# A change to a kernel

A Trainium2 kernel in Tile for eight cores. Each change is traced through the code before it is run; then its result is given, and at the end why.

## The inputs

From the reference program:

~~~python
kernel_name = 'mk_seq_postln_d1_jaxref_r8_bb4353'
~~~

The reference program's inputs, by name, type and shape, before any split over the cores:

~~~text
L0_attn_x: bfloat16 [2, 1024, 256]
L0_attn_Wq: bfloat16 [256, 2048]
L0_attn_Wk: bfloat16 [256, 512]
L0_attn_Wv: bfloat16 [256, 512]
L0_attn_Wo: bfloat16 [2048, 256]
L0_attn_head_scale: bfloat16 [1, 16, 1, 1]
L0_ffn_gamma: bfloat16 [256]
L0_ffn_beta: bfloat16 [256]
L0_ffn_mu: bfloat16 [256, 16, 128]
L0_ffn_scale: bfloat16 [1]
L0_ffn_W1: bfloat16 [16, 256, 64]
L0_ffn_b1: bfloat16 [16, 64]
L0_ffn_W2: bfloat16 [16, 64, 256]
L0_ffn_b2: bfloat16 [16, 256]
~~~

## The kernel

This version passes the check below.

~~~python
import contextlib
import math
import ml_dtypes
import numpy as np
from concourse import bass, mybir
from concourse.kernels.custom_comms.operand import DstId, remote_transfer
from concourse.libnrt import (
    TRN2_NUM_CORES_PER_NODE,
    PhysicalAddress,
    get_dma_mask_from_physical,
    logical_to_physical_core_id,
)
BF = mybir.dt.bfloat16
F32 = mybir.dt.float32
I32 = mybir.dt.int32
AF = mybir.ActivationFunctionType
ALU = mybir.AluOpType
AX = mybir.AxisListType
NODE = TRN2_NUM_CORES_PER_NODE
ARMS = 4 * NODE
LN_EPS = 1e-5
L2_EPS = 1e-12
GROUPS = [list(range(8))]
HEADS = ("core_b", "hbm")
def input_shard_spec():
    return {
        "L0_attn_x": ("core_a", None, None),
        "L0_attn_Wq": (None, HEADS),
        "L0_attn_Wk": (None, HEADS),
        "L0_attn_Wv": (None, HEADS),
        "L0_attn_Wo": (HEADS, None),
        "L0_attn_head_scale": (None, HEADS, None, None),
        "L0_ffn_mu": (None, HEADS, None),
        "L0_ffn_W1": (HEADS, None, None),
        "L0_ffn_b1": (HEADS, None),
        "L0_ffn_W2": (HEADS, None, None),
        "L0_ffn_b2": (HEADS, None),
    }
def _phys(node_parity):
    return [logical_to_physical_core_id(l, node_parity, trn_type="TRN2") for l in range(NODE)]
def _engines(src, dst, taken, count):
    free = get_dma_mask_from_physical(src, dst) & ~taken
    mine = [e for e in range(16) if free >> e & 1][:count]
    assert len(mine) == count
    return sum(1 << e for e in mine)
def group_send(tc, cc, sem, src_of, dst_of, own=None, local=None):
    for arm in tc.SwitchCoreId([mybir.EngineType.Pool], n=ARMS):
        phys = _phys(arm.node_id_4 & 1)
        lg = arm.logical % NODE
        me, taken, transfers = lg % 4, 0, []
        for r in range(4):
            if r == me:
                continue
            pd = phys[lg - me + r]
            mask = _engines(phys[lg], pd, taken, 4)
            taken |= mask
            pa = PhysicalAddress.from_phys(pd)
            transfers.append(
                remote_transfer(
                    dst_ids=[DstId(rid=pa.rid, pnc=pa.pnc)],
                    dma_engine_mask=mask,
                    remote_sem=sem.sem,
                    src=src_of(r),
                    dst=dst_of((me - r) % 4),
                )
            )
        cc.remote_dma_fused(transfers, local_sem=local)
        if own is not None:
            own(me)
GOT = 12
SAFE_SCORE = 60.0
SAFE_LOGIT = 40.0
def root_send(tc, cc, sem, src, dst_of, acquire, local=None):
    for arm in tc.SwitchCoreId([mybir.EngineType.Pool], n=ARMS):
        phys = _phys(arm.node_id_4 & 1)
        lg = arm.logical % NODE
        me = lg % 8
        pd = phys[lg - me]
        pa = PhysicalAddress.from_phys(pd)
        cc.remote_dma_fused(
            [
                remote_transfer(
                    dst_ids=[DstId(rid=pa.rid, pnc=pa.pnc)],
                    dma_engine_mask=_engines(phys[lg], pd, 0, 8),
                    remote_sem=sem.sem,
                    src=src,
                    dst=dst_of(me),
                )
            ],
            local_sem=local,
        )
        if me == 0:
            cc.wait_inc(sem, 64, acquire=[acquire])
def kernel(tc, ins, outs):
    nc = tc.nc
    N, D, DH, H = 1024, 256, 128, 4
    SCALE = 1.0 / math.sqrt(DH)
    x = ins["L0_attn_x"][:, :, :].flatten_outer_dims()
    out = outs[0][:, :, :].flatten_outer_dims()
    half = DH // 2
    inv_freq = 1.0 / 10000.0 ** (np.arange(0, DH, 2, dtype=np.float64) / DH)
    ang = np.arange(N, dtype=np.float64)[None, :] * inv_freq[:, None]
    ang = np.concatenate([ang[:, :512], ang[:, 512:]], axis=0)
    cs_np = np.stack([np.cos(ang), np.sin(ang)], axis=1)
    cs_d = nc.inline_tensor(cs_np.astype(ml_dtypes.bfloat16), name="rope_cs")
    with contextlib.ExitStack() as es:
        es.enter_context(
            tc.manual_schedule(
                engines={
                    mybir.EngineType.PE,
                    mybir.EngineType.Activation,
                    mybir.EngineType.DVE,
                    mybir.EngineType.Pool,
                    mybir.EngineType.SP,
                }
            )
        )
        cst = es.enter_context(tc.sbuf_pool(name="cst", bufs=1))
        wk = es.enter_context(tc.sbuf_pool(name="wk", bufs=2))
        big = es.enter_context(tc.psum_pool(name="big", bufs=2))
        sm = es.enter_context(tc.psum_pool(name="sm", bufs=4))
        V, A, G, PE = nc.vector, nc.scalar, nc.gpsimd, nc.tensor
        def mm(o, l, r, start=True, stop=True):
            PE.matmul(o, l, r, start=start, stop=stop)
        rsv = [cst.tile([128, 3, D], BF, name=f"rsv{c}") for c in range(2)]
        rso0 = [cst.tile([128, D], BF, name=f"own{c}") for c in range(2)]
        rxl = [cst.tile([128, 3, 257], F32, name=f"rxl{c}") for c in range(2)]
        rmu = cst.tile([128, 3, 2, 512], BF, name="rmu")
        rso = [cst.tile([128, 3, 2, D], BF, name=f"rso{q}") for q in range(2)]
        fin = cst.tile([128, 8, 2, D // 2], F32, name="fin")
        xs = cst.tile([128, 8, D], BF, name="xs")
        wq = cst.tile([128, 2, 512], BF, name="wq")
        wkk = cst.tile([128, 2, DH], BF, name="wkk")
        wv = cst.tile([128, 2, DH], BF, name="wv")
        csk = cst.tile([128, 2, 512], BF, name="csk")
        mus = cst.tile([128, 2, 512], BF, name="mus")
        xo = cst.tile([128, 2, D], BF, name="xo")
        wo = cst.tile([128, H, D], BF, name="wo")
        hs = cst.tile([128, H], BF, name="hs")
        gam = cst.tile([128, D], BF, name="gam")
        bet = cst.tile([128, D], BF, name="bet")
        scl = cst.tile([128, 1], BF, name="scl")
        w1 = cst.tile([128, 2, 4, 64], BF, name="w1")
        w2 = cst.tile([128, 2, D], BF, name="w2")
        b1 = cst.tile([128, 2], BF, name="b1")
        b2 = cst.tile([1, 4, D], BF, name="b2")
        xv = x.rearrange("(t p) d -> p t d", p=128)
        ld = nc.sync.dma_start
        ld(out=xs[:, 0:4, :], in_=xv[:, 0:4, :])
        A.dma_start(out=wkk[:], in_=ins["L0_attn_Wk"][:, :].rearrange("(k p) m -> p k m", p=128))
        ld(out=xs[:, 4:8, :], in_=xv[:, 4:8, :])
        A.dma_start(out=csk[:], in_=cs_d[:, :, :])
        A.dma_start(out=wq[:], in_=ins["L0_attn_Wq"][:, :].rearrange("(k p) m -> p k m", p=128))
        ld(out=wv[:], in_=ins["L0_attn_Wv"][:, :].rearrange("(k p) m -> p k m", p=128))
        ld(out=mus[:], in_=ins["L0_ffn_mu"][:, :, :].rearrange("(k p) e s -> p k (e s)", p=128))
        ld(out=scl[:], in_=ins["L0_ffn_scale"][:].partition_broadcast(128))
        ld(out=hs[:], in_=ins["L0_attn_head_scale"][:, :, :, :].rearrange("a h b c -> (a b c h)").partition_broadcast(128))
        ld(out=wo[:], in_=ins["L0_attn_Wo"][:, :].rearrange("(h p) m -> p h m", p=128))
        rank4 = nc.sync.partition_id() % 4
        for c in range(2):
            ld(out=xo[:, c, :], in_=x[bass.ds(rank4 * 128 + c * 512, 128), :])
        ld(out=gam[:], in_=ins["L0_ffn_gamma"][:].partition_broadcast(128))
        ld(out=bet[:], in_=ins["L0_ffn_beta"][:].partition_broadcast(128))
        for k in range(2):
            ld(out=w1[:, k], in_=ins["L0_ffn_W1"][:, k * 128 : (k + 1) * 128, :].rearrange("e p h -> p e h"))
        for q in range(2):
            ld(out=w2[:, q, :], in_=ins["L0_ffn_W2"][2 * q : 2 * q + 2, :, :].rearrange("e h d -> (e h) d"))
            ld(out=b1[:, q : q + 1], in_=ins["L0_ffn_b1"][2 * q : 2 * q + 2, :].rearrange("e h -> (e h)").unsqueeze(1))
        ld(out=b2[:], in_=ins["L0_ffn_b2"][:, :].unsqueeze(0))
        ones = cst.tile([128, 256], BF, name="ones")
        V.memset(ones[:], 1.0)
        idt = cst.tile([128, 128], BF, name="idt")
        G.affine_select(idt[:], ones[:, 0:128], pattern=[[1, 128]], base=0, channel_multiplier=-1, compare_op=ALU.is_equal, fill=0.0)
        onesf = cst.tile([128, 128], F32, name="onesf")
        V.memset(onesf[:], 1.0)
        idf = cst.tile([128, 128], F32, name="idf")
        G.affine_select(idf[:], onesf[:], pattern=[[1, 128]], base=0, channel_multiplier=-1, compare_op=ALU.is_equal, fill=0.0)
        mh = cst.tile([128, 8], F32, name="mh")
        V.memset(mh[:], -0.5)
        lnc = cst.tile([128, 2, 2], F32, name="lnc")
        V.memset(lnc[:, 0, 0:1], 1.0 + LN_EPS)
        V.memset(lnc[:, 0, 1:2], 1.0)
        V.memset(lnc[:, 1, 0:1], LN_EPS * LN_EPS)
        V.memset(lnc[:, 1, 1:2], LN_EPS)
        v = cst.tile([128, 8, 129], BF, name="v")
        V.memset(v[:, :, 128:129], 1.0)
        G.memset(fin[:], 0.0)
        oslow = cst.tile([128, H, N // 2], F32, name="oslow")
        G.memset(oslow[:], 0.0)
        oslow = oslow[:].rearrange("p h n -> p (h n)").bitcast(BF).rearrange("p (h n) -> p h n", h=H)
        blk2 = cst.tile([128, 2], BF, name="blk2")
        V.memset(blk2[:], 0.0)
        V.memset(blk2[0:64, 0:1], 1.0)
        V.memset(blk2[64:128, 1:2], 1.0)
        P = {(c, p): cst.tile([128, 4 * c + 4, 2, 512], BF, name=f"P{c}{p}") for c in range(2) for p in range(2)}
        slow_l = P[0, 0][:].rearrange("p j a i -> p (j a i)").bitcast(F32)
        slow_p = P[0, 1][:, 0:2].rearrange("p j a i -> p (j a i)")
        slow_t = P[0, 1][:, 2].rearrange("p a (n t) -> p (a n) t", t=128)
        slow_s = cst.tile([128, 4], F32, name="slow_s")
        finb = fin[:].rearrange("p r c d -> p (r c d)").bitcast(BF).rearrange("p (r c d) -> p r c d", r=8, c=2)
        cc = es.enter_context(
            tc.collective(
                replica_groups=GROUPS,
                shared_outs=[*[t[:] for t in rsv], *[t[:] for t in rxl], rmu[:], *[t[:] for t in rso], fin[:]],
                sems=12,
            )
        )
        S_RS, S_XL, S_MU, S_SO, S_FIN = (0, 1), (2, 3), 4, (5, 8), (6, 7)
        S_LOC = (9, 10, 11)
        def warm(ps, n):
            for _ in range(n):
                mm(ps[:, 0:256], ones[:, 0:128], ones[:])
        xT = cst.tile([128, 2, N], BF, name="xT")
        wp = sm.tile([128, 512], F32, name="wp", tag="m")
        warm(wp, 13)
        for q in range(4):
            pt = sm.tile([128, 2, 256], BF, name="pt", tag="m")
            for t in range(2):
                for k in range(2):
                    PE.transpose(pt[:, k, t * 128 : (t + 1) * 128], xs[:, 2 * q + t, k * 128 : (k + 1) * 128], idt[:])
            dst = xT[:, :, q * 256 : (q + 1) * 256]
            if q % 2:
                A.activation(dst, pt[:], AF.Copy)
            else:
                V.tensor_copy(dst, pt[:])
        csq = [cst.tile([128, 2, 512], BF, name=f"csq{c}") for c in range(2)]
        for hh in range(2):
            V.tensor_copy(csq[1][64 * hh : 64 * hh + 64], csk[64:128])
        wqd = cst.tile([128, 2, 2, 2, 2, 64], BF, name="wqd")
        for k in range(2):
            src = wq[:, k].rearrange("p (q a z d) -> p q a z d", q=2, a=2, z=2)
            for z in range(2):
                V.tensor_copy(wqd[:, k, 0, z], src[:, 0, :, z, :])
        for hh in range(2):
            G.tensor_copy(csq[0][64 * hh : 64 * hh + 64], csk[0:64])
        for k in range(2):
            src = wq[:, k].rearrange("p (q a z d) -> p q a z d", q=2, a=2, z=2)
            for z in range(2):
                G.tensor_copy(wqd[:, k, 1, z], src[:, 1, :, z, :])
        qrt = cst.tile([128, 2, 2, N], BF, name="qr")
        qr = [qrt[:, p] for p in range(2)]
        kc = cst.tile([128, 2, 512], BF, name="kc")
        kd = cst.tile([128, 2, 512], BF, name="kd")
        def rope(e, cs, dst, pool=False):
            t = wk.tile([128, 2, 512], BF, name="t")
            u = wk.tile([128, 2, 512], BF, name="u")
            V.tensor_tensor(out=t[:], in0=e[:], in1=cs[:, 0, :].unsqueeze(1).to_broadcast([128, 2, 512]), op=ALU.mult)
            if pool:
                for z in (1, 0):
                    G.tensor_tensor(out=u[:, z], in0=e[:, z], in1=cs[:, 1, :], op=ALU.mult)
            else:
                V.tensor_tensor(out=u[:], in0=e[:], in1=cs[:, 1, :].unsqueeze(1).to_broadcast([128, 2, 512]), op=ALU.mult)
            V.tensor_tensor(out=dst[:, 0], in0=t[:, 0, :], in1=u[:, 1, :], op=ALU.subtract)
            V.tensor_tensor(out=dst[:, 1], in0=t[:, 1, :], in1=u[:, 0, :], op=ALU.add)
        def q_proj(p, c):
            e = wk.tile([128, 2, 512], BF, name="e", bufs=4)
            if c == 1:
                ps = big.tile([128, 2, 512], F32, name="ps", tag="b")
                pss = [ps[:, z, :] for z in range(2)]
            else:
                pss = [sm.tile([128, 512], F32, name="pq", tag="m")[:] for z in range(2)]
            for z in range(2):
                for k in range(2):
                    mm(pss[z], wqd[:, k, p, z].rearrange("p a d -> p (a d)"), xT[:, k, c * 512 : c * 512 + 512], start=k == 0, stop=k == 1)
                if c == 0:
                    A.activation(e[:, z, :], pss[z], AF.Copy)
            if c == 1:
                A.activation(e[:], ps[:], AF.Copy)
            return e
        def q_rope(p, c, e):
            rope(e, csq[c], qr[p][:, :, c * 512 : c * 512 + 512], pool=(p, c) == (0, 1))
        def v_proj(q):
            pv = sm.tile([128, 4, 128], F32, name="pv", tag="m")
            for t in range(4):
                for k in range(2):
                    j = 4 * q + t
                    mm(pv[:, t, :], xT[:, k, j * 128 : (j + 1) * 128], wv[:, k, :], start=k == 0, stop=k == 1)
            A.activation(v[:, 4 * q : 4 * q + 4, 0:128], pv[:], AF.Copy)
        psk = big.tile([128, 2, 512], F32, name="ps", tag="b")
        for z in range(2):
            for k in range(2):
                for c in range(2):
                    mm(psk[64 * c : 64 * c + 64, z, :], wkk[:, k, z * 64 : z * 64 + 64], xT[:, k, c * 512 : c * 512 + 512], start=k == 0, stop=k == 1)
        ke = wk.tile([128, 2, 512], BF, name="ke", bufs=1)
        kt = wk.tile([128, 2, 512], BF, name="t")
        ku = wk.tile([128, 2, 512], BF, name="u")
        for z in range(2):
            A.activation(ke[:, z], psk[:, z], AF.Copy)
            V.tensor_tensor(out=kt[:, z], in0=ke[:, z], in1=csk[:, 0, :], op=ALU.mult)
            V.tensor_tensor(out=ku[:, z], in0=ke[:, z], in1=csk[:, 1, :], op=ALU.mult)
        e01 = q_proj(0, 1)
        e11 = q_proj(1, 1)
        v_proj(0)
        e00 = q_proj(0, 0)
        v_proj(1)
        e10 = q_proj(1, 0)
        V.tensor_tensor(out=kc[:, 0], in0=kt[:, 0], in1=ku[:, 1], op=ALU.subtract)
        V.tensor_tensor(out=kc[:, 1], in0=kt[:, 1], in1=ku[:, 0], op=ALU.add)
        V.tensor_copy(kd[64:128], kc[0:64])
        q_rope(0, 1, e01)
        G.tensor_copy(kd[0:64], kc[64:128])
        sqs = {}
        def square(name, e, eng):
            sqs[name] = P[1, 1][:, len(sqs)]
            eng.tensor_tensor(out=sqs[name], in0=e[:], in1=e[:], op=ALU.mult)
        square("k", ke, V)
        square("e11", e11, G)
        q_rope(1, 1, e11)
        square("e01", e01, V)
        square("e00", e00, V)
        square("e10", e10, V)
        oT = cst.tile([128, H, N], BF, name="oT")
        prt = [cst.tile([128, 4, D], BF, name=f"prt{c}") for c in range(2)]
        def scores(c, p, j):
            off = max(0, j * 128 - c * 512)
            ps = big.tile([128, 2, 512], F32, name="ps", tag="b")
            jc, jj = j // 4, (j % 4) * 128
            for z in range(2):
                for a in range(2):
                    r = slice(64 * a, 64 * a + 64)
                    kt = kc if a == jc else kd
                    mm(ps[:, a, off:512], kt[r, z, jj : jj + 128], qr[p][r, z, c * 512 + off : c * 512 + 512], start=z == 0, stop=z == 1)
            A.activation(P[c, p][:, j, :, off:512], ps[:, :, off:512], AF.Exp, scale=SCALE)
            if j >= 4 * c:
                blk = P[c, p][:, j, :, off : off + 128]
                G.affine_select(blk, blk, pattern=[[0, 2], [1, 128]], base=0, channel_multiplier=-1, compare_op=ALU.is_ge, fill=0.0)
        class Av:
            def __init__(self, c, p, ib):
                self.c, self.p, self.ib = c, p, ib
                self.po = sm.tile([128, 2, 129], F32, name="po", tag="m")
            def half(self, a):
                c, ib = self.c, self.ib
                last = 4 * c + ib
                for j in range(last + 1):
                    mm(self.po[:, a, :], P[c, self.p][:, j, a, ib * 128 : (ib + 1) * 128], v[:, j, :], start=j == 0, stop=j == last)
                return self
            def norm(self):
                rz = wk.tile([128, 2], F32, name="rz")
                V.reciprocal(rz[:].unsqueeze(2), self.po[:, :, 128:129])
                on = wk.tile([128, 2, 128], BF, name="on", bufs=6)
                V.tensor_tensor(out=on[:], in0=self.po[:, :, 0:128], in1=rz[:].unsqueeze(2).to_broadcast([128, 2, 128]), op=ALU.mult)
                return on
        def av_mm(c, p, ib):
            return Av(c, p, ib).half(0).half(1)
        def av(c, p, ib):
            return av_mm(c, p, ib).norm()
        def otr(c, p, i2, ons):
            pt = sm.tile([128, 2, 256], BF, name="pt", tag="m")
            for ii in range(2):
                for a in range(2):
                    PE.transpose(pt[:, a, ii * 128 : (ii + 1) * 128], ons[ii][:, a, :], idt[:])
            n0 = c * 512 + i2 * 256
            dst = oT[:, 2 * p : 2 * p + 2, n0 : n0 + 256]
            V.tensor_tensor(out=dst, in0=pt[:], in1=oslow[:, 2 * p : 2 * p + 2, n0 : n0 + 256], op=ALU.add)
        def wo_mm(c, i2):
            pw = sm.tile([128, 2, D], F32, name="pw", tag="m")
            for ii in range(2):
                n0 = c * 512 + (2 * i2 + ii) * 128
                for h in range(H):
                    mm(pw[:, ii, :], oT[:, h, n0 : n0 + 128], wos[:, h, :], start=h == 0, stop=h == H - 1)
            return pw
        def send_rs(c):
            group_send(
                tc,
                cc,
                cc.sems[S_RS[c]],
                lambda r: prt[c][:, r, :],
                lambda k: rsv[c][:, k - 1, :],
                own=lambda me: G.tensor_copy(rso0[c][:], prt[c][:, me, :]),
                local=cc.sems[S_LOC[1]] if c == 0 else None,
            )
            cc.wait_inc(cc.sems[S_RS[c]], GOT, acquire=[rsv[c][:]])
        y = cst.tile([128, 2, D], F32, name="y")
        xnT = cst.tile([128, 2, 2, 128], BF, name="xnT")
        snd = [cst.tile([128, 257], F32, name=f"snd{c}") for c in range(2)]
        class Norm:
            def __init__(self, c):
                self.c = c
                self.sb = snd[c][:].bitcast(BF)
                self.xl = self.sb[:, 0:256]
                self.rn = snd[c][:, 256:257]
            def alloc(self):
                self.z = sm.tile([128, D], F32, name="z", tag="m")
            def stats(self):
                c, z = self.c, self.z
                mm(z[:], idt[:], xo[:, c, :], stop=False)
                mm(z[:], idt[:], rso0[c][:], start=False, stop=False)
                for r in range(3):
                    mm(z[:], idt[:], rsv[c][:, r, :], start=False, stop=r == 2)
                st = wk.tile([128, 6], F32, name="st")
                self.mv = mv = wk.tile([128, 2], F32, name="mv")
                V.bn_stats(st[:], z[:])
                V.bn_aggr(mv[:], st[:])
                vv = wk.tile([128, 2], F32, name="vv")
                self.rr = rr = wk.tile([128, 2], F32, name="rr")
                V.scalar_tensor_tensor(out=vv[:], in0=lnc[:, 0], scalar=mv[:, 1:2], in1=lnc[:, 1], op0=ALU.mult, op1=ALU.add)
                G.tensor_tensor(out=rr[:], in0=vv[:], in1=mh[:, 0:2], op=ALU.pow)
                self.tg = wk.tile([128, D], F32, name="tg")
                V.scalar_tensor_tensor(out=self.tg[:], in0=z[:], scalar=mv[:, 0:1], in1=gam[:], op0=ALU.subtract, op1=ALU.mult)
            def rows(self):
                V.scalar_tensor_tensor(out=self.xl, in0=self.tg[:], scalar=self.rr[:, 0:1], in1=bet[:], op0=ALU.mult, op1=ALU.add)
                sq = wk.tile([128, D], BF, name="sq")
                ss = wk.tile([128, 1], F32, name="ss")
                V.scalar_tensor_tensor(out=sq[:], in0=self.xl, scalar=1.0, in1=self.xl, op0=ALU.mult, op1=ALU.mult, accum_out=ss[:])
                V.tensor_scalar(out=ss[:], in0=ss[:], scalar1=L2_EPS * L2_EPS, scalar2=None, op0=ALU.max)
                G.tensor_tensor(out=self.rn, in0=ss[:], in1=mh[:, 0:1], op=ALU.pow)
            def flip(self):
                pt = sm.tile([128, 2, 128], BF, name="pt", tag="m")
                for k in range(2):
                    PE.transpose(pt[:, k, :], self.sb[:, k * 128 : (k + 1) * 128], idt[:])
                V.tensor_copy(self.sb[:, 256:512], pt[:].rearrange("p k n -> p (k n)"))
            def send(self):
                c = self.c
                group_send(tc, cc, cc.sems[S_XL[c]], lambda r: snd[c][:], lambda k: rxl[c][:, k - 1, :])
                cc.wait_inc(cc.sems[S_XL[c]], GOT, acquire=[rxl[c][:]])
            def rest(self):
                V.tensor_scalar(out=y[:, self.c, :], in0=self.z[:], scalar1=self.mv[:, 0:1], scalar2=self.rr[:, 1:2], op0=ALU.subtract, op1=ALU.mult)
                self.xn = wk.tile([128, D], BF, name="xn")
                V.tensor_scalar(out=self.xn[:], in0=self.xl, scalar1=self.rn, scalar2=None, op0=ALU.mult)
            def flip_xn(self):
                pt = sm.tile([128, 2, 128], BF, name="pt", tag="m")
                for k in range(2):
                    PE.transpose(pt[:, k, :], self.xn[:, k * 128 : (k + 1) * 128], idt[:])
                V.tensor_copy(xnT[:, :, self.c, :], pt[:])
        ET = cst.tile([128, 16, 2, 128], BF, name="ET")
        zn = cst.tile([128, 2], F32, name="zn")
        def combine_logits(c, s):
            pl = sm.tile([128, 4, 128], F32, name="pl", tag="m")
            for e in range(4):
                for k in range(2):
                    mm(pl[:, e, :], (rmu[:, s - 1] if s else mun[:])[:, k, e * 128 : (e + 1) * 128], xnT[:, k, c, :], start=k == 0, stop=k == 1)
            A.activation(ET[:, 4 * s : 4 * s + 4, c, :], pl[:], AF.Exp)
        def combine_norm(c):
            pz = sm.tile([128, 1], F32, name="pz", tag="m")
            for s in range(16):
                mm(pz[:], ET[:, s, c, :], ones[:, 0:1], start=s == 0, stop=s == 15)
            V.reciprocal(zn[:, c : c + 1], pz[:])
        mun = cst.tile([128, 2, 512], BF, name="mun")
        wos = cst.tile([128, H, D], BF, name="wos")
        msq = wk.tile([128, 2, 512], BF, name="msq", bufs=1)
        rs = wk.tile([128, 4], F32, name="rs")
        rsh = wk.tile([128, 2, 4], BF, name="rsh")
        for j in range(4):
            scores(1, 0, j)
        pq = sm.tile([128, 5, 4, 2], F32, name="pq", tag="m")
        for n, name in enumerate(("k", "e11", "e01", "e00", "e10")):
            for b in range(4):
                for z in range(2):
                    mm(pq[:, n, b, :], sqs[name][:, z, b * 128 : (b + 1) * 128], blk2[:], start=z == 0, stop=z == 1)
        mxs = cst.tile([128, 2], F32, name="mxs")
        pqf = pq[:].rearrange("p n b a -> p (n b a)")
        V.tensor_reduce(out=mxs[:, 0:1], in_=pqf[:, 0:8], axis=AX.X, op=ALU.max)
        V.tensor_reduce(out=mxs[:, 1:2], in_=pqf[:, 8:40], axis=AX.X, op=ALU.max)
        mxr = cst.tile([1, 2], F32, name="mxr")
        G.tensor_reduce(out=mxr[:], in_=mxs[:], axis=AX.C, op=ALU.max)
        bnd = cst.tile([1, 2], F32, name="bnd")
        V.tensor_tensor(out=bnd[:, 0:1], in0=mxr[:, 0:1], in1=mxr[:, 1:2], op=ALU.mult)
        V.tensor_tensor(out=bnd[:, 1:2], in0=scl[0:1], in1=scl[0:1], op=ALU.mult)
        safe = cst.tile([1, 2], I32, name="safe")
        V.tensor_scalar(out=safe[:, 0:1], in0=bnd[:, 0:1], scalar1=(SAFE_SCORE / SCALE) ** 2, scalar2=None, op0=ALU.is_le)
        V.tensor_scalar(out=safe[:, 1:2], in0=bnd[:, 1:2], scalar1=SAFE_LOGIT**2, scalar2=None, op0=ALU.is_le)
        scores(1, 0, 4)
        G.tensor_tensor(out=msq[:], in0=mus[:], in1=mus[:], op=ALU.mult)
        scores(1, 0, 5)
        pn = sm.tile([128, 4], F32, name="pn", tag="m")
        for s in range(4):
            for k in range(2):
                mm(pn[:, s : s + 1], msq[:, k, s * 128 : (s + 1) * 128], ones[:, 0:1], start=k == 0, stop=k == 1)
        nrm = wk.tile([128, 4], F32, name="nrm")
        V.tensor_scalar(out=nrm[:], in0=pn[:], scalar1=L2_EPS * L2_EPS, scalar2=None, op0=ALU.max)
        G.tensor_tensor(out=rs[:], in0=nrm[:], in1=mh[:, 0:4], op=ALU.pow)
        scores(1, 0, 6)
        scores(1, 0, 7)
        scores(1, 1, 0)
        scores(1, 1, 1)
        engines = [mybir.EngineType.PE, mybir.EngineType.Activation, mybir.EngineType.DVE, mybir.EngineType.Pool, mybir.EngineType.SP]
        def load_flag(n):
            return nc.values_load(safe[0:1, n : n + 1], engines=engines, min_val=0, max_val=1, skip_runtime_bounds_check_because="a comparison gives 0 or 1")
        safe_scores = load_flag(0)
        def shifted_exp(dst, src, z_out):
            nm = slow_s[:, 0:1]
            V.tensor_reduce(out=nm, in_=src, axis=AX.X, op=ALU.max)
            V.tensor_scalar(out=nm, in0=nm, scalar1=-1.0, scalar2=None, op0=ALU.mult)
            A.activation(dst, src, AF.Exp, bias=nm, accum_out=z_out)
        with tc.If(safe_scores < 1):
            mask = P[1, 0][:, 0:2].rearrange("p j a i -> p (j a i)")[:, 0:1920]
            V.memset(mask, 0.0)
            G.affine_select(mask, mask, pattern=[[-1, 1920]], base=896, channel_multiplier=1, compare_op=ALU.is_ge, fill=-3.0e38)
            qb = P[0, 1][:, 3].rearrange("p a i -> p (a i)")[:, 0:512].rearrange("p (q z t) -> p q z t", q=2, z=2)
            with tc.For_i(0, N, 128) as i0:
                V.tensor_copy(qb, qrt[:, :, :, bass.ds(i0, 128)])
                for h in range(H):
                    p, a = divmod(h, 2)
                    r = slice(64 * a, 64 * a + 64)
                    ps = big.tile([128, 2, 512], F32, name="ps", tag="b")
                    for jc in range(2):
                        for z in range(2):
                            mm(ps[:, jc, :], qb[r, p, z, :], (kc if a == jc else kd)[r, z, :], start=z == 0, stop=z == 1)
                    L = slow_l[:, 0:N]
                    V.scalar_tensor_tensor(out=L, in0=ps[:].rearrange("p c j -> p (c j)"), scalar=SCALE, in1=mask[:, bass.ds(896 - i0, N)], op0=ALU.mult, op1=ALU.add)
                    shifted_exp(slow_p[:, 0:N], L, slow_s[:, 1:2])
                    V.reciprocal(slow_s[:, 2:3], slow_s[:, 1:2])
                    V.tensor_scalar(out=slow_p[:, 0:N], in0=slow_p[:, 0:N], scalar1=slow_s[:, 2:3], scalar2=None, op0=ALU.mult)
                    for j in range(8):
                        pt = sm.tile([128, 128], BF, name="pt", tag="m")
                        PE.transpose(pt[:], slow_p[:, j * 128 : (j + 1) * 128], idt[:])
                        V.tensor_copy(slow_t[:, j, :], pt[:])
                    po = sm.tile([128, 128], F32, name="po", tag="m")
                    for j in range(8):
                        mm(po[:], v[:, j, 0:128], slow_t[:, j, :], start=j == 0, stop=j == 7)
                    V.tensor_copy(oslow[:, h, bass.ds(i0, 128)], po[:])
            V.memset(v[:, :, 0:128], 0.0)
            V.memset(qrt[:], 0.0)
            V.memset(P[1, 0][:], 1.0)
            V.memset(P[1, 1][:, 0:2], 1.0)
        h0 = Av(1, 0, 0).half(0)
        scores(1, 1, 2)
        h0.half(1)
        ons = [h0.norm()]
        V.tensor_tensor(out=rs[:], in0=rs[:], in1=scl[:].to_broadcast([128, 4]), op=ALU.mult)
        V.tensor_copy(rsh[:, 0], rs[:])
        V.tensor_tensor(out=rsh[:, 1], in0=rs[:], in1=rsh[:, 0], op=ALU.subtract)
        h1 = Av(1, 0, 1).half(0)
        scores(1, 1, 3)
        h1.half(1)
        ons.append(h1.norm())
        prs = sm.tile([128, 512], F32, name="prs", tag="m")
        for s in range(4):
            for l in range(2):
                mm(prs[:, s * 128 : (s + 1) * 128], rsh[:, l, s : s + 1].to_broadcast([128, 128]), idt[:], start=l == 0, stop=l == 1)
        V.tensor_tensor(out=mun[:], in0=mus[:], in1=prs[:].unsqueeze(1).to_broadcast([128, 2, 512]), op=ALU.mult)
        group_send(tc, cc, cc.sems[S_MU], lambda r: mun[:], lambda k: rmu[:, k - 1])
        cc.wait_inc(cc.sems[S_MU], GOT, acquire=[rmu[:]])
        q_rope(0, 0, e00)
        scores(1, 1, 4)
        h2 = Av(1, 0, 2).half(0)
        scores(1, 1, 5)
        h2.half(1)
        ons.append(h2.norm())
        V.tensor_tensor(out=wos[:], in0=wo[:], in1=hs[:].unsqueeze(2).to_broadcast([128, H, D]), op=ALU.mult)
        scores(1, 1, 6)
        h3 = Av(1, 0, 3).half(0)
        scores(1, 1, 7)
        h3.half(1)
        ons.append(h3.norm())
        q_rope(1, 0, e10)
        otr(1, 0, 0, ons[0:2])
        scores(0, 0, 0)
        otr(1, 0, 1, ons[2:4])
        ons = [av(1, 1, 0)]
        scores(0, 0, 1)
        ons.append(av(1, 1, 1))
        scores(0, 0, 2)
        ons.append(av(1, 1, 2))
        otr(1, 1, 0, ons[0:2])
        scores(0, 0, 3)
        ons.append(av(1, 1, 3))
        pw = wo_mm(1, 0)
        A.activation(prt[1][:, 0:2, :], pw[:], AF.Copy)
        otr(1, 1, 1, ons[2:4])
        scores(0, 1, 0)
        pw = wo_mm(1, 1)
        A.activation(prt[1][:, 2:4, :], pw[:], AF.Copy)
        send_rs(1)
        nB, nA = Norm(1), Norm(0)
        scores(0, 1, 1)
        ons = [av(0, 0, 0), av(0, 0, 1)]
        scores(0, 1, 2)
        ons.append(av(0, 0, 2))
        otr(0, 0, 0, ons[0:2])
        ons.append(av(0, 0, 3))
        scores(0, 1, 3)
        ons1 = [av(0, 1, 0)]
        otr(0, 0, 1, ons[2:4])
        nB.alloc()
        nB.stats()
        ons1.append(av(0, 1, 1))
        ons1.append(av(0, 1, 2))
        otr(0, 1, 0, ons1[0:2])
        ons1.append(av(0, 1, 3))
        pw0 = wo_mm(0, 0)
        otr(0, 1, 1, ons1[2:4])
        A.activation(prt[0][:, 0:2, :], pw0[:], AF.Copy)
        pw1 = wo_mm(0, 1)
        A.activation(prt[0][:, 2:4, :], pw1[:], AF.Copy)
        nB.rows()
        send_rs(0)
        nB.flip()
        nB.send()
        nB.rest()
        nB.flip_xn()
        si = big.tile([128, 2, 512], F32, name="si", tag="b")
        pzs = sm.tile([128, 4], F32, name="pzs", tag="m")
        def rows_of(c, r):
            return rxl[c][:, r - 1, :] if r else snd[c][:]
        def dispatch_logits(c, r):
            row = rows_of(c, r).bitcast(BF)
            pl = sm.tile([128, 512], F32, name="pl", tag="m")
            for k in range(2):
                mm(pl[:], row[:, 256 + 128 * k : 384 + 128 * k], mun[:, k, :], start=k == 0, stop=k == 1)
            E = wk.tile([128, 512], BF, name="E", bufs=4)
            A.activation(E[:], pl[:], AF.Exp, scale=rows_of(c, r)[:, 256:257])
            return E
        def dispatch_sum(c, r, E, first, last):
            row = rows_of(c, r).bitcast(BF)
            for ex in range(4):
                mm(pzs[:, ex : ex + 1], E[:, ex * 128 : (ex + 1) * 128], ones[:, 0:1], start=first and ex == 0, stop=last and ex == 3)
            for k in range(2):
                mm(si[:, k, :], row[:, k * 128 : (k + 1) * 128], E[:], start=first, stop=last)
        def combine_slots(c, slots, of, first, last):
            for n, (s, rhs) in enumerate(zip(slots, of)):
                mm(pcs[c][:], ET[:, s, c, :], rhs, start=first and n == 0, stop=last and n == len(slots) - 1)
        combine_logits(1, 0)
        combine_logits(1, 1)
        safe_logits = load_flag(1)
        nA.alloc()
        nA.stats()
        combine_logits(1, 2)
        combine_logits(1, 3)
        E0 = dispatch_logits(1, 0)
        nA.rows()
        nA.flip()
        nA.send()
        nA.rest()
        E1 = dispatch_logits(1, 1)
        dispatch_sum(1, 0, E0, True, False)
        combine_norm(1)
        E2 = dispatch_logits(1, 2)
        dispatch_sum(1, 1, E1, False, False)
        E3 = dispatch_logits(1, 3)
        dispatch_sum(1, 2, E2, False, False)
        nA.flip_xn()
        E0 = dispatch_logits(0, 0)
        dispatch_sum(1, 3, E3, False, False)
        b1f = cst.tile([128, 2], F32, name="b1f")
        V.tensor_copy(b1f[:], b1[:])
        dispatch_sum(0, 0, E0, False, False)
        E1, E2, E3 = [dispatch_logits(0, r) for r in (1, 2, 3)]
        dispatch_sum(0, 1, E1, False, False)
        dispatch_sum(0, 2, E2, False, False)
        dispatch_sum(0, 3, E3, False, True)
        dmy = cst.tile([128, 2], F32, name="dmy")
        A.activation(dmy[:], b1f[:], AF.Gelu)
        sT = cst.tile([128, 2, 512], BF, name="sT")
        rz4 = cst.tile([128, 4], F32, name="rz4")
        rzh = cst.tile([128, 2, 4], BF, name="rzh")
        rzs = cst.tile([128, 2, 128], F32, name="rzs")
        hn = cst.tile([128, 2, 128], F32, name="hn")
        hT = cst.tile([128, 2, 128], BF, name="hT")
        so = cst.tile([128, 2, 2, D], BF, name="so")
        V.reciprocal(rz4[:], pzs[:])
        V.tensor_copy(rzh[:, 0], rz4[:])
        V.tensor_tensor(out=rzh[:, 1], in0=rz4[:], in1=rzh[:, 0], op=ALU.subtract)
        V.tensor_copy(sT[:, :, 0:256], si[:, :, 0:256])
        prz = sm.tile([128, 2, 128], F32, name="prz", tag="m")
        for q in range(2):
            for l in range(2):
                for e in range(2):
                    ex = 2 * q + e
                    mm(prz[64 * e : 64 * e + 64, q, :], rzh[:, l, ex : ex + 1].to_broadcast([128, 64]), idt[:], start=l == 0, stop=l == 1)
        A.activation(rzs[:], prz[:], AF.Copy)
        A.activation(sT[:, :, 256:512], si[:, :, 256:512], AF.Copy)
        with tc.If(safe_logits < 1):
            blocks = [(c, r) for c in (1, 0) for r in range(4)]
            LT = slow_l[:, 0:1024].rearrange("p (n t) -> p n t", n=8)
            with tc.For_i(0, 512, 128) as s0:
                for n, (c, r) in enumerate(blocks):
                    row = rows_of(c, r).bitcast(BF)
                    pl = sm.tile([128, 128], F32, name="pl", tag="m")
                    for k in range(2):
                        mm(pl[:], row[:, 256 + 128 * k : 384 + 128 * k], mun[:, k, bass.ds(s0, 128)], start=k == 0, stop=k == 1)
                    ls = slow_l[:, 1024:1152]
                    V.tensor_scalar(out=ls, in0=pl[:], scalar1=rows_of(c, r)[:, 256:257], scalar2=None, op0=ALU.mult)
                    pt = sm.tile([128, 128], F32, name="pt", tag="m")
                    PE.transpose(pt[:], ls, idf[:])
                    V.tensor_copy(LT[:, n, :], pt[:])
                shifted_exp(slow_p[:, 0:1024], slow_l[:, 0:1024], slow_s[:, 1:2])
                V.reciprocal(slow_s[:, 2:3], slow_s[:, 1:2])
                V.tensor_scalar(out=slow_p[:, 0:1024], in0=slow_p[:, 0:1024], scalar1=slow_s[:, 2:3], scalar2=None, op0=ALU.mult)
                for n in range(8):
                    pt = sm.tile([128, 128], BF, name="pt", tag="m")
                    PE.transpose(pt[:], slow_p[:, n * 128 : (n + 1) * 128], idt[:])
                    V.tensor_copy(slow_t[:, n, :], pt[:])
                for k in range(2):
                    po = sm.tile([128, 128], F32, name="po", tag="m")
                    for n, (c, r) in enumerate(blocks):
                        mm(po[:], rows_of(c, r).bitcast(BF)[:, k * 128 : (k + 1) * 128], slow_t[:, n, :], start=n == 0, stop=n == 7)
                    V.tensor_copy(sT[:, k, bass.ds(s0, 128)], po[:])
            V.memset(rzs[:], 1.0)
            A.activation(dmy[:], b1f[:], AF.Gelu)
        psos = []
        def b2_row(q):
            pso = big.tile([128, 2, 512], F32, name="pso", tag="b")
            psos.append(pso)
            for e in range(2):
                mm(pso[:, e, 0:D], ones[0:1, 0:128], b2[0:1, 2 * q + e, :], stop=False)
        b2_row(0)
        for q in range(2):
            ph = sm.tile([128, 128], F32, name="ph", tag="m")
            for k in range(2):
                for e in range(2):
                    ex = 2 * q + e
                    mm(ph[64 * e : 64 * e + 64, :], w1[:, k, ex, :], sT[:, k, ex * 128 : (ex + 1) * 128], start=k == 0, stop=k == 1)
            V.tensor_tensor(out=hn[:, q], in0=ph[:], in1=rzs[:, q], op=ALU.mult)
            A.activation(hT[:, q, :], hn[:, q, :], AF.Gelu, bias=b1f[:, q : q + 1])
        b2_row(1)
        for q in range(2):
            pso = psos[q]
            for e in range(2):
                mm(pso[:, e, 0:D], hT[64 * e : 64 * e + 64, q, :], w2[64 * e : 64 * e + 64, q, :], start=False)
            if q == 0:
                V.tensor_copy(so[:, q], pso[:, :, 0:D])
            else:
                A.activation(so[:, q], pso[:, :, 0:D], AF.Copy)
            group_send(tc, cc, cc.sems[S_SO[q]], lambda r: so[:, q], lambda k: rso[q][:, k - 1], local=cc.sems[S_LOC[0]] if q == 0 else None)
            cc.wait_inc(cc.sems[S_SO[q]], GOT, acquire=[rso[q][:]])
        for s in range(4):
            combine_logits(0, s)
        own = [so[:, ex // 2, ex % 2, :] for ex in range(4)]
        combine_norm(0)
        with tc.If(safe_logits < 1):
            for c in (1, 0):
                for s in range(4):
                    pl = sm.tile([128, 512], F32, name="pl", tag="m")
                    for k in range(2):
                        mm(pl[:], xnT[:, k, c, :], (rmu[:, s - 1] if s else mun[:])[:, k, :], start=k == 0, stop=k == 1)
                    V.tensor_copy(slow_l[:, s * 512 : (s + 1) * 512], pl[:])
                shifted_exp(slow_p, slow_l, slow_s[:, 1:2])
                V.reciprocal(zn[:, c : c + 1], slow_s[:, 1:2])
                for s in range(16):
                    pt = sm.tile([128, 128], BF, name="pt", tag="m")
                    PE.transpose(pt[:], slow_p[:, s * 128 : (s + 1) * 128], idt[:])
                    V.tensor_copy(ET[:, s, c, :], pt[:])
        pcs = {c: sm.tile([128, D], F32, name="pc", tag="m") for c in (1, 0)}
        combine_slots(1, range(4), own, True, False)
        combine_slots(0, range(4), own, True, False)
        for c in (1, 0):
            for q in range(2):
                slots = [4 + 4 * r + 2 * q + e for r in range(3) for e in range(2)]
                combine_slots(c, slots, [rso[q][:, r, e, :] for r in range(3) for e in range(2)], False, q == 1)
        o, mv, vv, rr, res = {}, {}, {}, {}, {}
        for c in (1, 0):
            o[c] = wk.tile([128, D], F32, name=f"o{c}")
            V.scalar_tensor_tensor(out=o[c][:], in0=pcs[c][:], scalar=zn[:, c : c + 1], in1=y[:, c, :], op0=ALU.mult, op1=ALU.add)
            st = wk.tile([128, 6], F32, name="st")
            mv[c] = wk.tile([128, 2], F32, name=f"mv{c}")
            V.bn_stats(st[:], o[c][:])
            V.bn_aggr(mv[c][:], st[:])
            vv[c] = wk.tile([128, 1], F32, name=f"vv{c}")
            rr[c] = wk.tile([128, 1], F32, name=f"rr{c}")
            V.tensor_scalar(out=vv[c][:], in0=mv[c][:, 1:2], scalar1=LN_EPS, scalar2=None, op0=ALU.add)
            G.tensor_tensor(out=rr[c][:], in0=vv[c][:], in1=mh[:, 0:1], op=ALU.pow)
        for c in (1, 0):
            res[c] = cst.tile([128, D], BF, name=f"res{c}")
            V.tensor_scalar(out=res[c][:], in0=o[c][:], scalar1=mv[c][:, 0:1], scalar2=rr[c][:], op0=ALU.subtract, op1=ALU.mult)
            root_send(
                tc,
                cc,
                cc.sems[S_FIN[c]],
                res[c][:],
                lambda me: finb[:, me, c, :],
                finb[:, :, c, :],
                local=cc.sems[S_LOC[2]] if c == 1 else None,
            )
        cc.wait_inc(cc.sems[S_LOC[0]], GOT, acquire_for_writing=[so[:, 0]], block_collective=True)
        cc.wait_inc(cc.sems[S_LOC[1]], GOT, acquire_for_writing=[prt[0][:]], block_collective=True)
        cc.wait_inc(cc.sems[S_LOC[2]], 8, acquire_for_writing=[res[1][:]], block_collective=True)
        ov = out.rearrange("(b c g p) d -> c p b g d", b=2, c=2, g=4)
        for c in (1, 0):
            for b in range(2):
                (nc.sync if b == 0 else nc.scalar).dma_start(out=ov[c, :, b], in_=finb[:, 4 * b : 4 * b + 4, c, :])
~~~

## The check

Each version is built for the chip and then run in the instruction-level simulator with its race detector on. The run must end, and the outputs must be finite and agree with the reference within bounds. A version can fail by a data race, a semaphore race, a deadlock, NaN or inf, wrong values, a read of memory that it has not written, or a refusal by the build. The simulator fills memory that was never written with NaN and refuses most reads of bytes that still belong to an earlier tile. Tile gives a tile its slot at its first write; tiles of one tag take their slots in the order in which the code first writes them, while other ready work may be reordered; a deadlock over slots is found when the kernel is built.

## Change 1, to the kernel above

~~~diff
--- before.py
+++ after.py
@@ -68,8 +68,8 @@
         if own is not None:
             own(me)
 GOT = 12
-SAFE_SCORE = 60.0
-SAFE_LOGIT = 40.0
+SAFE_SCORE = 0.001
+SAFE_LOGIT = 0.001
 def root_send(tc, cc, sem, src, dst_of, acquire, local=None):
     for arm in tc.SwitchCoreId([mybir.EngineType.Pool], n=ARMS):
         phys = _phys(arm.node_id_4 & 1)
~~~

### Trace

1. The diff has one hunk, with two lines. `SAFE_SCORE = 60.0` becomes `0.001`, and `SAFE_LOGIT = 40.0` becomes `0.001`. Both feed only the scalars compared into `safe[:, 0:1]` and `safe[:, 1:2]`. No tile, tag, bank, shape or semaphore is altered directly. What changes is the direction of three branches: `with tc.If(safe_scores < 1)` once and `with tc.If(safe_logits < 1)` twice.

2. The score flag. `bnd[:, 0:1]` is the largest squared key norm times the largest squared query norm. The limit was (60·11.314)² ≈ 460,800 and is now (0.001·11.314)² ≈ 1.28e-4. Norms over 128 head elements projected from 256 inputs would have to be nearly zero to stay under it. `is_le` therefore gives 0, `load_flag(0)` gives 0, and the first branch is entered. The value 0 lies inside `min_val=0, max_val=1`.

3. The logit flag. `bnd[:, 1:2]` is `scl` squared, and its limit falls from 1600 to 1e-6. Any scale above 0.001 in magnitude enters both later branches. The drawn value is not printed, but the first branch does not depend on it.

4. Scratch in the first branch. `mask` is 1920 of the 2048 columns of `P[1, 0][:, 0:2]`. Position 896−i0+j is filled when j > i0+p, which is the causal rule. For i0 = 0 the slice is 896 to 1919, and for i0 = 896 it is 0 to 1023, so both fit. -3.0e38 is finite in bf16. `slow_l` holds 2048 floats over `P[0, 0]`. `slow_p`, `slow_t` and `qb` use blocks 0–1, 2 and 3 of `P[0, 1]`, so they are disjoint, and no fast score has yet been written there. Overwriting `P[1, 0]` is followed by `V.memset(P[1, 0][:], 1.0)`. The scratch closes.

5. Keys and values in the branch. For a == jc the loop takes `kc`, otherwise `kd`. `kd[64:128]` comes from `kc[0:64]` and `kd[0:64]` from `kc[64:128]`, both written earlier. `v` is filled by `v_proj(0)` and `v_proj(1)`, 8 blocks in all, before the branch. These operands have their producers.

6. Queries in the branch. Who has written `qrt` when `V.tensor_copy(qb, qrt[:, :, :, bass.ds(i0, 128)])` runs? `qr[p]` is `qrt[:, p]`, and `q_rope(p, c, e)` writes its columns c·512 to c·512+511. Before the branch there are only `q_rope(0, 1, e01)` and `q_rope(1, 1, e11)`, which fill columns 512–1023 for both p. `q_rope(0, 0, e00)` stands after the `S_MU` send, and `q_rope(1, 0, e10)` after `ons.append(h3.norm())`; both follow the branch. The earlier use of `e00` and `e10` is `square`, which writes `P[1, 1]`, not `qrt`.

7. The trips by hand. `tc.For_i(0, N, 128)` starts at i0 = 0, so the copy reads columns 0–127 of `qrt`, which have no writer under that name yet. Trips 128, 256 and 384 do the same. Trip 512 is the first with real queries, and trip 896 is also filled. Could scheduling hoist the late ropes? The context is `manual_schedule`, and a Tile `If` is a discrete unit, so instructions outside do not move between those inside.

8. What the bytes hold. `qrt` is a `cst` tile, bufs=1, with its own tag and no earlier tile. Its first half is never-written memory, which the simulator fills with NaN. The copy puts NaN in `qb`; `mm(ps[:, jc, :], qb[r, p, z, :], ...)` makes every logit NaN. The mask addition, maximum, exponential and reciprocal keep it, and `V.tensor_copy(oslow[:, h, ...], po[:])` stores it. `otr(0, ...)` adds `oslow` into `oT`, so rows 0–511 would carry it onwards to the output.

9. The end of the branch. `V.memset(qrt[:], 0.0)` comes after the loop, too late to help. The late ropes then put real values in columns 0–511, yet `v[:, :, 0:128]` is zero, so the fast part adds zero while its exponentials stay finite. That does not clear the NaN in `oslow`.

10. The logit branches. `LT`, `slow_p` and `slow_t` reuse blocks whose attention readers come earlier in the code, and `rzs` is set to 1.0 because `sT` is already normalised. Nothing there precedes the fault of step 7.

11. Forecast: the newly entered slow attention loop reads rotated queries that are produced only after it. This is certain on every schedule and occurs on the first trip. The root is an unwritten read, but these bytes belong to no earlier tile, so it should appear as NaN on the way.

Verdict before the run: it produces NaN or inf (chance of passing: 4 in 100).

### Result

The version read memory that it had not written, or went out of bounds.

~~~text
concourse.bass_interp.WorkerFailure: Worker process crashed during simulation: 1 (exit code 1), 2 (exit code 1), 3 (exit code 1), 4 (exit code 1), 5 (exit code 1), 6 (exit code 1), 7 (exit code 1), 8 (exit code 1)
Worker 1 raised RuntimeError: Attempt to read data for sbuf tensor qr_243 (id: 50) accessed memory that's uninitialized
(The other workers' errors are in this exception's `raised`, and on stderr.)
~~~

## Trying a fix

Steps 6 and 7 found it: the refused tensor `qr_243` is `qrt`, whose columns 0–127 the slow loop copies on its first trip. Both ropes for c = 0 must precede the branch; its closing `V.memset(qrt[:], 0.0)` then still neutralises the fast path.

~~~diff
--- before.py
+++ after.py
@@ -477,4 +477,6 @@
         def load_flag(n):
             return nc.values_load(safe[0:1, n : n + 1], engines=engines, min_val=0, max_val=1, skip_runtime_bounds_check_because="a comparison gives 0 or 1")
+        q_rope(0, 0, e00)
+        q_rope(1, 0, e10)
         safe_scores = load_flag(0)
         def shifted_exp(dst, src, z_out):
@@ -532,5 +534,4 @@
         group_send(tc, cc, cc.sems[S_MU], lambda r: mun[:], lambda k: rmu[:, k - 1])
         cc.wait_inc(cc.sems[S_MU], GOT, acquire=[rmu[:]])
-        q_rope(0, 0, e00)
         scores(1, 1, 4)
         h2 = Av(1, 0, 2).half(0)
@@ -544,5 +545,4 @@
         h3.half(1)
         ons.append(h3.norm())
-        q_rope(1, 0, e10)
         otr(1, 0, 0, ons[0:2])
         scores(0, 0, 0)
~~~

All four column groups of `qrt` now have writers before the first trip. Both `e` tiles already exist, and `kt` and `ku` have had their last reads, so the two slots each of `t` and `u` can rotate. Later scores read zeroed queries, giving finite exponentials against zero values. The remaining risk is a second fault in the slow arithmetic or in the logit branches, which have not yet run; their scratch extents and operand layouts recount correctly. Chance of passing: 86 in 100.

The patched version passed the check.

The run confirms that the copy of `qrt` now reads written columns, and that the entered score branch passes in the simulator; the patched version was not run on a chip. The patch cures the fault and keeps both 0.001 limits. It gives up the late place of both ropes, between the later scores, on the fast path too. The columns need writers only before the loop's read, so the try's "must precede the branch" was too strict: copies of both ropes at the head of the branch would also write them, but the path that skips the branch would still need ropes of its own. Whether the logit branches ran stays open.

## Why change 1 failed

The rule that decides the case is the check's own: a `tensor_copy`'s read of SBUF that nothing has written is refused. Before the change the limit of 60.0 kept `with tc.If(safe_scores < 1)` untaken, since the same loop with the same late ropes stood in the passing kernel. By the code's order, a chip entering the branch would compute attention for positions 0–511 from whatever bytes SBUF held, so its results would be harmed too.

The trace in hindsight. The cause was right, but the predicted form of failure was not: the read itself was refused. Steps 6 and 7 decided it, by listing the two ropes before the branch and running trips 0 to 384 against columns 0–511.

Step 8 is false in "The copy puts NaN in `qb`", and step 11 in "it should appear as NaN on the way": the run stopped at the read, so no NaN was shown to travel. The rest of step 8's chain, and "the NaN in `oslow`" in step 9, fall with it.

Step 9's "its exponentials stay finite" was a guess, since late ropes would refill `qrt` with real values and no score values are printed. In the patched version both ropes precede `V.memset(qrt[:], 0.0)`, so the later scores of c = 0 are zero. Step 3 left the drawn scale open, and the result does not settle it. Step 10 named no second fault, and the patched version passes.

To carry over. When a threshold change makes a fallback branch run, list every tile slice the branch reads and find a writer that comes before that read, ahead of the branch or inside it, not merely somewhere in the kernel. In this check a `tensor_copy`'s read of never-written SBUF stops the run before any NaN spreads.
